# A change to a kernel

A Trainium2 kernel in Tile. Each change is traced through the code before it is run; then its result is given, and at the end why.

## The inputs

From the reference program:

~~~python
kernel_name = 'mk_xattn_ffn_d4_seqx_r8_9a5f14'
~~~

The reference program's inputs, by name, type and shape:

~~~text
x: float32 [32, 64, 256]
ctx_2048: float32 [32, 64, 256]
L0_xattn_gamma: float32 []
L0_ffn_gate_w: float32 [704, 256]
L0_ffn_up_w: float32 [704, 256]
L0_ffn_down_w: float32 [256, 704]
L0_ffn_gate_s: float32 [704]
L0_ffn_up_s: float32 [704]
L0_ffn_down_s: float32 [256]
L1_xattn_Wq: float32 [256, 256]
L1_xattn_bq: float32 [256]
L1_xattn_Wkv: float32 [256, 512]
L1_xattn_bkv: float32 [512]
L1_xattn_Wp: float32 [256, 256]
L1_xattn_bp: float32 [256]
L1_ffn_wq: float32 [256, 2048]
L1_ffn_bq: float32 [2048]
L1_ffn_wk: float32 [256, 2048]
L1_ffn_bk: float32 [2048]
L1_ffn_wv: float32 [256, 2048]
L1_ffn_bv: float32 [2048]
L1_ffn_wo: float32 [2048, 256]
L1_ffn_bo: float32 [256]
L1_ffn_ln1_w: float32 [256]
L1_ffn_ln1_b: float32 [256]
L1_ffn_ln2_w: float32 [256]
L1_ffn_ln2_b: float32 [256]
L1_ffn_w_gate: float32 [256, 4]
L1_ffn_we1: float32 [4, 256, 256]
L1_ffn_be1: float32 [4, 256]
L1_ffn_we2: float32 [4, 256, 256]
L1_ffn_be2: float32 [4, 256]
L2_xattn_w_in: float32 [192, 64]
L2_xattn_b_in: float32 [192]
L2_xattn_w_out: float32 [64, 64]
L2_xattn_b_out: float32 [64]
L2_xattn_w_ct: float32 [64, 64]
L2_xattn_b_ct: float32 [64]
L2_ffn_w1: float32 [1024, 256]
L2_ffn_g1: float32 [256]
L2_ffn_w2: float32 [1024, 256]
L2_ffn_g2: float32 [256]
L2_ffn_w3: float32 [256, 1024]
L2_ffn_g3: float32 [1024]
L3_ffn_gate_w: float32 [8, 256]
L3_ffn_w_gate: float32 [8, 256, 176]
L3_ffn_w_up: float32 [8, 256, 176]
L3_ffn_w_down: float32 [8, 176, 256]
L3_ffn_sw_gate: float32 [256, 352]
L3_ffn_sw_up: float32 [256, 352]
L3_ffn_sw_down: float32 [352, 256]
~~~

## The kernel

This version passes the check below. Parts that the changes do not touch are left out, as marked.

~~~python
from contextlib import ExitStack
import numpy as np
import concourse.bass as bass
import concourse.tile as tile
from concourse import mybir
from concourse._compat import with_exitstack
F32 = mybir.dt.float32
BF = mybir.dt.bfloat16
I16 = mybir.dt.int16
AF = mybir.ActivationFunctionType
ALU = mybir.AluOpType
AX = mybir.AxisListType
PSUM = bass.MemoryType.PSUM
P = 128
T = 2048
D = 256
NT = T // P
NG = 4
RND = 1.5 * 2.0**23
NEG = -1.0e30
# ... lines 21 to 23 left out
def tile_net(ctx: ExitStack, tc: tile.TileContext, a: dict, out: bass.AP):
    nc = tc.nc
    V, S, G, PE = nc.vector, nc.scalar, nc.gpsimd, nc.tensor
    def bc(ap, axis, shape):
        return ap.unsqueeze(axis).to_broadcast(shape)
    const = ctx.enter_context(tc.tile_pool(name="const", bufs=1, side="left"))
# ... lines 30 to 39 left out
    xs = [const.tile([P, D], F32, name=f"x{i}") for i in range(NT)]
    cs = [const.tile([P, D], F32, name=f"c{i}") for i in range(NT)]
    def fetch(i):
        nc.sync.dma_start(xs[i], a["x"][i * P : (i + 1) * P, :])
        nc.sync.dma_start(cs[i], a["ctx_2048"][i * P : (i + 1) * P, :])
    AHEAD = 5
    for i in range(AHEAD if STAGES[0] == "A" else NT):
        fetch(i)
    pending = []
    def ln_stats(pool, srcs):
        n = len(srcs)
        mv = pool.tile([P, n, 2], F32, name="mv")
        for j, src in enumerate(srcs):
            st = pool.tile([P, 6], F32, name="bnst")
            V.bn_stats(st, src)
            V.bn_aggr(mv[:, j, :], st)
        ve = pool.tile([P, n], F32, name="ve")
        V.tensor_scalar(ve, mv[:, :, 1], 1e-5, None, ALU.add)
        rstd = pool.tile([P, n], F32, name="rstd")
        G.tensor_tensor(rstd, ve, mhalf[:, :n], ALU.pow)
        return mv, rstd
    def ln_apply(dst, src, mv, rstd, j):
        V.tensor_scalar(dst, src, mv[:, j, 0:1], rstd[:, j : j + 1], ALU.subtract, ALU.mult)
    def transpose_to(psum, src, tag, name):
        tp = psum.tile([P, 2, P], F32, tag=tag, name=name)
        for c in range(2):
            PE.transpose(tp[:, c, :], src[:, c * P : (c + 1) * P], ident)
        return tp
    def bcast_row(pool, src, n, name):
        t = pool.tile([P, n], F32, name=name)
        nc.sync.dma_start(t, src.partition_broadcast(P) if len(src.shape) == 1 else src.to_broadcast([P, n]))
        return t
    def load(pool, shape, src, name, eng=None):
        t = pool.tile(shape, F32, name=name)
        (eng or nc.sync).dma_start(t, src)
# ... lines 75 to 87 left out
            masks.append(s)
            vals.append(m)
            if k == 0:
                cur = pool.tile([P, n, e], F32, name="t2p")
                V.scalar_tensor_tensor(cur, s, -4.0, p, ALU.mult, ALU.add)
        return masks, vals
    def softmax_small(pool, logits, n, e):
        m = pool.tile([P, n], F32, name="smm")
        V.tensor_reduce(m, logits, AX.X, ALU.max)
        d = pool.tile([P, n, e], F32, name="smd")
        V.tensor_tensor(d, logits, bc(m, 2, [P, n, e]), ALU.subtract)
        S.activation(d, d, AF.Exp)
        s = pool.tile([P, n], F32, name="sms")
        V.tensor_reduce(s, d, AX.X, ALU.add)
        V.reciprocal(s, s)
        p = pool.tile([P, n, e], F32, name="smp")
        V.tensor_tensor(p, d, bc(s, 2, [P, n, e]), ALU.mult)
        return p
    def attention_constants(pool):
        k = {}
        sel3 = pool.tile([P, 16, P], BF, name="sel3")
        G.memset(sel3[0:96], 1.0)
        G.memset(sel3[96:P], 0.0)
        for t in range(3):
            G.affine_select(
                sel3[32 * t : 32 * t + 32], sel3[32 * t : 32 * t + 32], [[-1, 16], [0, P]], ALU.is_equal, 0.0,
                base=0, channel_multiplier=1,
            )
        k["sel3"] = sel3
        k["vmo"], k["nm3"] = [], []
        for b in range(2):
            vmo = pool.tile([P, 2, 4, 160], F32, name=f"vmo{b}")
            V.memset(vmo, 0.0)
            for lc in range(2):
                for q in range(4):
                    o = 32 * q + (8 * q + 16) % 32
                    V.memset(vmo[:, lc, :, o : o + 8], 1.0)
            k["vmo"].append(vmo)
            nm3 = pool.tile([P, D], BF, name=f"nm3{b}")
            V.memset(nm3, 0.0)
            k["nm3"].append(nm3)
        k["st"] = []
        for b in range(4):
            pair = {}
            for kind in "qk":
                pair[kind] = pool.tile([P, 16, D], BF, name=f"st{kind}{b}")
                (V if kind == "q" else G).memset(pair[kind][64:P], 0.0)
            k["st"].append(pair)
        i3 = ident.rearrange("p (c m) -> p c m", m=32)
        k["shift"], k["mask"] = [], []
        for r in range(2):
            sh = pool.tile([P, 4, 32], F32, name=f"shift{r}")
            G.memset(sh, 0.0)
            G.tensor_copy(sh[:, :, 16 * r : 16 * r + 16], i3[:, :, 16 - 16 * r : 32 - 16 * r])
            k["shift"].append(sh.rearrange("p c m -> p (c m)"))
        for r in range(2):
            m = pool.tile([P, 1], F32, name=f"mask{r}")
            V.tensor_reduce(m, k["shift"][1 - r], AX.X, ALU.add)
            k["mask"].append(m)
        return k
    def values_of(vmo, lc):
        return vmo[:, lc].rearrange("p c (q z) -> p c q z", z=40)[:, :, :, 0:8]
# ... lines 150 to 162 stand in the diff
        st = k["st"][i % 4][kind]
        for a_ in range(3):
            for b_ in range(3):
# ... lines 166 to 172 stand in the diff
        qr = banded(band)
        negm = pool.tile([P, 2, 16], F32, name="negm")
        for qc in range(2):
            lo, hi = qr[qc]
            for hp in range(8):
                sc = psum.tile([P, 2, D], F32, tag="s1", name=f"s1_{i}_{qc}_{hp}", bufs=2)
                if band is not None:
                    PE.matmul(
                        sc[:, :, lo:hi], identb, band[:, qc, :, lo:hi], start=True, stop=False, skip_group_check=True,
                    )
                for hh in range(2):
                    PE.matmul(
                        sc[:, hh, lo:hi], qs[:, 2 * hp + hh, qc * P : (qc + 1) * P], ks[:, 2 * hp + hh, lo:hi],
                        start=band is None, stop=True, skip_group_check=band is not None,
                    )
                V.tensor_reduce(negm[:, qc, 2 * hp : 2 * hp + 2], sc[:, :, lo:hi], AX.X, ALU.max, negate=True)
                yield
        tp = psum.tile([P, 2, P], F32, tag="tp", name=f"nmT_{i}")
        for qc in range(2):
# ... lines 192 to 200 stand in the diff
        G.tensor_tensor(nm3[64:80], r, t, ALU.subtract)
        nms[i] = nm3
        yield
    def attend_unit(pool, psum, k, qs, ks, nm3, band, scale, i, u):
        q, lc = divmod(u, 2)
        lo, hi = banded(band)[lc]
        sc = psum.tile([P, 4, D], F32, tag="s2", name=f"s2_{i}_{u}", bufs=2)
        for c in range(4):
# ... lines 209 to 214 stand in the diff
            if lc == 0:
                parts = [((0, 64), 64, 1, -1), ((64, 192), 64 - 64, -1, 1)]
            else:
                parts = [((64, 192), 64 - 128 + 64, 1, -1), ((192, 256), 64 + 128 - 192, -1, 1)]
            for (s0, s1), base, step, chan in parts:
                G.affine_select(
# ... lines 221 to 227 stand in the diff
        for c in range(4):
            PE.matmul(
                o[32 * c : 32 * c + 32, q // 2, lo:hi], vmo[:, lc, c, 32 * q : 32 * q + 32], e[:, c, lo:hi],
                start=u == 0, stop=q % 2 == 1 and lc == 1, skip_group_check=True,
            )
    def normalised(pool, psum, k, oc, i):
# ... lines 234 to 280 stand in the diff
    def run_A(w, side):
        with ExitStack() as es:
            cp = es.enter_context(tc.tile_pool(name="Ac", bufs=1, side=side))
            pool = es.enter_context(tc.tile_pool(name="Aw", bufs=2, side=side))
            dram = es.enter_context(tc.tile_pool(name="Ad", bufs=4, space=bass.MemoryType.DRAM))
            psum = es.enter_context(tc.tile_pool(name="Ap", bufs=1, space=PSUM))
            k = attention_constants(cp)
            st = {}
            def prepare(i):
                if i + AHEAD < NT:
# ... lines 291 to 314 stand in the diff
            w[nm] = load(wp, [P, 2, 704], a[f"L0_ffn_{nm}_w"].rearrange("(c p) n -> p c n", p=P), f"w{nm}")
            w[nm + "_s"] = load(wp, [P, 6], a[f"L0_ffn_{nm}_s"], f"s{nm}")
        dn = wp.tile([P, 6, D], F32, name="wdown")
        nc.sync.dma_start(dn[:, 0:5, :], a["L0_ffn_down_w"][0:640, :].rearrange("(c p) n -> p c n", p=P))
        nc.sync.dma_start(dn[0:64, 5, :], a["L0_ffn_down_w"][640:704, :])
        w["down"] = dn
        w["down_s"] = bcast_row(wp, a["L0_ffn_down_s"], D, "sdown")
        return w
    def run_B(w, side):
        with tc.tile_pool(name="Bw", bufs=2, side=side) as pool, tc.tile_pool(
            name="Bp", bufs=2, space=PSUM
        ) as psum:
            for g in range(NG):
                ids = range(4 * g, 4 * g + 4)
                xnT = norm_T(pool, psum, ids)
                hT = pool.tile([P, 6, 512], F32, name="hT")
                for ic in range(6):
                    m = P if ic < 5 else 64
                    gp = psum.tile([P, 512], F32, name="gp")
                    up = psum.tile([P, 512], F32, name="up")
                    for t, nm in ((gp, "gate"), (up, "up")):
                        for c in range(2):
                            PE.matmul(
                                t[:m], w[nm][:, c, ic * P : ic * P + m], xnT[:, c, :], start=c == 0, stop=c == 1
                            )
                    sg = pool.tile([P, 512], F32, name="sg")
                    S.activation(sg[:m], gp[:m], AF.Silu, scale=w["gate_s"][:m, ic : ic + 1])
                    V.scalar_tensor_tensor(
                        hT[:m, ic, :], up[:m], w["up_s"][:m, ic : ic + 1], sg[:m], ALU.mult, ALU.mult
                    )
                for j, i in enumerate(ids):
                    op = psum.tile([P, D], F32, name="op")
                    for ic in range(6):
                        m = P if ic < 5 else 64
                        PE.matmul(
                            op, hT[:m, ic, j * P : (j + 1) * P], w["down"][:m, ic, :], start=ic == 0, stop=ic == 5
                        )
                    t = pool.tile([P, D], F32, name="t")
                    V.tensor_tensor(t, op, w["down_s"], ALU.mult)
                    G.tensor_tensor(xs[i], xs[i], t, ALU.add)
    def norm_T(pool, psum, ids, src=None, wb=None, keep=None):
        src = xs if src is None else src
        mv, rstd = ln_stats(pool, [src[i] for i in ids])
        xnT = pool.tile([P, 2, 512], F32, name="xnT")
        for j, i in enumerate(ids):
            xn = pool.tile([P, D], F32, name="xn")
            ln_apply(xn, src[i], mv, rstd, j)
            if keep is not None:
                keep(i, xn)
            tp = transpose_to(psum, xn, "tp", f"xnT_{i}")
            dst = xnT[:, :, j * P : (j + 1) * P]
            if wb is None:
                S.copy(dst, tp)
            else:
                for c in range(2):
                    S.activation(
                        dst[:, c, :], tp[:, c, :], AF.Identity, bias=wb[1][:, c : c + 1], scale=wb[0][:, c : c + 1]
                    )
        return xnT
    def load_C(wp):
        w = {}
        w["q"] = load(wp, [P, 2, D], a["L1_xattn_Wq"].rearrange("(c p) n -> p c n", p=P), "wq")
# ... lines 377 to 386 left out
    def run_C(w, side):
        H, HD = 16, 16
        with ExitStack() as es:
            qkp = es.enter_context(tc.tile_pool(name="Cqk", bufs=1, side=side))
            kT = qkp.tile([P, 8, T], BF, name="kT")
            vz = qkp.tile([P, NT, 4, 4, 64], BF, name="vz")
# ... lines 393 to 397 left out
            S.mul(w["q"], w["q"], 0.25)
            S.mul(w["bq"], w["bq"], 0.25)
            def scales(pool, t, nm):
# ... lines 401 to 407 left out
                V.reciprocal(rs, s)
                return s, rs
            with tc.tile_pool(name="C1v", bufs=1, side=side) as vp, tc.tile_pool(
                name="C1w", bufs=3, side=side
            ) as pool, tc.tile_pool(name="C1p", bufs=2, space=PSUM) as psum:
                vall = vp.tile([P, NT, D], F32, name="vall")
                for i in range(NT):
                    tp = transpose_to(psum, cs[i], "tp", f"cT_{i}")
                    cT = pool.tile([P, 2, P], F32, name="cT")
                    S.copy(cT, tp)
# ... lines 418 to 430 left out
                    S.copy(kp[:, :, 0, :], k3)
                    G.tensor_tensor(k3, k3, kp[:, :, 0, :], ALU.subtract)
                    S.copy(kp[:, :, 1, :], k3)
# ... lines 434 to 455 left out
                V.reciprocal(rsv, svb)
# ... lines 457 to 463 left out
                for i in range(NT):
# ... lines 465 to 470 left out
            with tc.tile_pool(name="C2w", bufs=1, side=side) as pool, tc.tile_pool(
                name="C2s", bufs=2, side=side
            ) as small, tc.tile_pool(name="C2e", bufs=2, side=side) as ep, tc.tile_pool(
                name="C2p", bufs=1, space=PSUM
            ) as psum, tc.manual_schedule():
                sq, nsq, sums, av = {}, {}, {}, {}
                def queries(i):
                    mv, rstd = ln_stats(pool, [xs[i]])
                    yield
                    xn = pool.tile([P, D], F32, name="xn")
                    ln_apply(xn, xs[i], mv, rstd, 0)
                    yield
                    tp = transpose_to(psum, xn, "tp", f"xnT_{i}")
                    xnT = pool.tile([P, 2, P], F32, name="xnT")
                    S.copy(xnT, tp)
                    yield
                    qp_ = psum.tile([P, D], F32, tag="tp", name=f"qps_{i}")
                    for c in range(2):
                        PE.matmul(qp_, xnT[:, c, :], w["q"][:, c, :], start=c == 0, stop=c == 1)
                    yield
# ... lines 491 to 497 left out
                    yield
                    qi = pool.tile([P, H, 4, HD], BF, name="qi")
                    V.tensor_scalar(qi, bc(q3, 2, [P, H, 4, HD]), RND, RND, ALU.add, ALU.subtract)
                    yield
                    tb = psum.tile([P, 8, P], BF, tag="tp", name=f"qTp_{i}")
# ... lines 503 to 506 left out
                    yield
                    z = qz[i % 2].rearrange("p (a b) t -> p a b t", b=2)
                    for b in range(2):
                        S.copy(z[64 * b : 64 * b + 64, :, b, :], tb[64 * b : 64 * b + 64])
                        yield
                def output(i):
                    avs = pool.tile([P, 4, P], F32, name="avs")
                    S.copy(avs, av[i])
                    yield
                    rs = small.tile([P, H], F32, name="rs")
                    V.tensor_tensor(rs, sums[i][:, 0, :], sums[i][:, 1, :], ALU.add)
                    V.reciprocal(rs, rs)
                    yield
                    tp = psum.tile([P, P], F32, tag="tp", name=f"rsT_{i}")
                    PE.transpose(tp[0:H, :], rs, ident)
                    rsT = small.tile([H, P], F32, name="rsT")
                    S.copy(rsT, tp[0:H, :])
                    yield
                    rb = psum.tile([P, 4, P], F32, tag="tp", name=f"rb_{i}")
# ... lines 526 to 530 left out
                    yield
                    V.tensor_tensor(avs, avs, rb, ALU.mult)
                    yield
                    op = psum.tile([P, D], F32, tag="tp", name=f"op_{i}")
                    for q in range(4):
                        PE.matmul(op, avs[:, q, :], w["p"][:, q, :], start=q == 0, stop=q == 3)
                    yield
                    t = pool.tile([P, D], F32, name="t")
                    V.tensor_tensor(t, op, w["bp"], ALU.add)
                    G.tensor_tensor(xs[i], xs[i], t, ALU.add)
                    yield
                def scores(n, part):
                    i, h = divmod(n, H)
                    sc = psum.tile([P, 1024], F32, tag=f"sc{part}", name=f"sc{part}_{n}", bufs=2 - part)
# ... lines 545 to 551 left out
                def product(n, eT):
                    i, h = divmod(n, H)
                    if h == 0:
                        av[i] = psum.tile([P, 4, P], F32, name=f"av_{i}", tag="av", bufs=1)
                    for kt in range(NT):
                        r0 = 64 * (kt % 2)
                        PE.matmul(
                            av[i][r0 : r0 + 64, h // 4, :], vz[:, kt, h // 4, h % 4, :], eT[:, kt, :],
                            start=h == 0 and kt < 2, stop=h == H - 1 and kt >= NT - 2, skip_group_check=True,
                        )
                for _ in queries(0):
                    pass
                N = NT * H
# ... lines 565 to 567 left out
                qs = out_ = iter(())
                for n in range(N + LAG):
                    i, h = divmod(n, H)
                    if h == 0 and i + 1 < NT:
                        qs = queries(i + 1)
                    if n < N:
                        if h == 0:
                            sums[i] = small.tile([P, 2, H], F32, name="sums", bufs=3)
                        mx = ep.tile([P, 2], F32, name="mx")
                        e = ep.tile([P, 1024], F32, name="e")
                        a_, b_ = sca.pop(n), scb.pop(n)
                        V.tensor_reduce(mx[:, 0:1], a_, AX.X, ALU.max)
                        V.tensor_scalar(e, b_, 1.0, mx[:, 0:1], ALU.mult, ALU.max, accum_out=mx[:, 1:2])
                        nb = ep.tile([P, 1], F32, name="nb")
                        V.tensor_scalar(nb, mx[:, 1:2], nsq[i][:, h : h + 1], LN255, ALU.mult, ALU.add)
                        ei = ep.tile([P, T], I16, name="ei")
                        for part, src in ((0, a_), (1, e)):
                            S.activation(
                                ei[:, part * 1024 : part * 1024 + 1024], src, AF.Exp, bias=nb,
                                scale=sq[i][:, h : h + 1], accum_out=sums[i][:, part, h : h + 1],
# ... lines 588 to 591 left out
                    if n - 1 in eis:
                        eb = ep.tile([P, T], BF, name="eb", bufs=3)
                        G.tensor_copy(eb, eis.pop(n - 1))
                        eTs[n - 1] = ep.tile([P, NT, P], BF, name="eT", bufs=4)
                        nc.sync.dma_start_transpose(eTs[n - 1], eb)
                    if n >= LAG:
                        product(n - LAG, eTs.pop(n - LAG))
                        if (n - LAG) % H == H - 1:
                            out_ = output((n - LAG) // H)
                    next(out_, None)
                    if h in (0, 1, 2, 3, 5, 7, 9, 10, 11):
                        next(qs, None)
                for _ in out_:
                    pass
# ... lines 606 to 618 left out
    def run_D(w, side):
        with tc.tile_pool(name="Dh", bufs=1, side=side) as hpool:
# ... lines 621 to 624 left out
            hs = [hpool.tile([P, D], F32, name=f"h{i}") for i in range(NT)]
            run_D_attention(w, side, hs)
            run_D_moe(w, side, hs)
    def run_D_attention(w, side, hs):
        scale = 1.0 / float(np.sqrt(128.0))
        NU = 64
        with ExitStack() as es:
            tpool = es.enter_context(tc.tile_pool(name="Dt", bufs=1, side=side))
            wpool = es.enter_context(tc.tile_pool(name="Dws", bufs=2, side=side))
            pool = es.enter_context(tc.tile_pool(name="Dw", bufs=2, side=side))
            psum = es.enter_context(tc.tile_pool(name="Dp", bufs=1, space=PSUM))
# ... lines 636 to 638 left out
            def inputs(g):
                ids = range(4 * g, 4 * g + 4)
                mv, rstd = ln_stats(pool, [xs[i] for i in ids])
                for j, i in enumerate(ids):
                    ln_apply(hs[i], xs[i], mv, rstd, j)
                mv, rstd = ln_stats(pool, [hs[i] for i in ids])
                for j, i in enumerate(ids):
                    hn = pool.tile([P, D], F32, name="hn")
                    ln_apply(hn, hs[i], mv, rstd, j)
                    G.tensor_tensor(hs[i], hs[i], w["bo"], ALU.add)
                    tp = transpose_to(psum, hn, "tp", f"hnTp_{i}")
                    for c in range(2):
                        S.activation(
                            hnT[g][:, c, j * P : (j + 1) * P], tp[:, c, :], AF.Identity,
                            bias=w["ln1_b"][:, c : c + 1], scale=w["ln1_w"][:, c : c + 1],
# ... lines 654 to 664 left out
            def values(b, j):
                hg, g = divmod(b, NG)
                if j == 0:
                    vs[b] = pool.tile([P, 4, 512], F32, name="v", bufs=3)
                wv = weights_of(hg)[0]
                vp = psum.tile([P, 512], F32, tag="vy", name="vp", bufs=2)
                for c in range(2):
                    PE.matmul(vp, hnT[g][:, c, j * P : (j + 1) * P], wv[:, c, :], start=c == 0, stop=c == 1)
                S.copy(vs[b][:, j, :], vp)
            def projections(u):
                b, hh = divmod(u, 4)
                hg, g = divmod(b, NG)
                h = 4 * hg + hh
                _, wq, wk, _ = weights_of(hg)
                qks[u] = []
                for nm, wt, bias in (("q", wq, w["bq"]), ("k", wk, w["bk"])):
# ... lines 681 to 686 left out
                    for h0, h1 in ((0, 64), (64, 0)):
                        S.activation(
# ... lines 689 to 693 left out
            def scores(u):
                qr, kr = qks.pop(u)
# ... lines 696 to 700 left out
                mx = pool.tile([P, 4], F32, name="mx")
                V.tensor_reduce(mx, sp, AX.X, ALU.max)
                s = pool.tile([P, 4, P], F32, name="s", bufs=3)
                V.tensor_tensor(s, sp, bc(mx, 2, [P, 4, P]), ALU.subtract)
                S.activation(s, s, AF.Exp, scale=scale)
                sm = pool.tile([P, 4], F32, name="sm")
                V.tensor_reduce(sm, s, AX.X, ALU.add)
                V.reciprocal(sm, sm)
                V.tensor_tensor(s, s, bc(sm, 2, [P, 4, P]), ALU.mult)
                ss[u] = s
            def transposed(u):
                s = ss.pop(u)
                tp = psum.tile([P, 4, P], F32, tag="tp", name="sTp")
# ... lines 714 to 716 left out
                S.copy(pTs[u], tp)
            def product(u):
                b, hh = divmod(u, 4)
                h = 4 * (b // NG) + hh
                pT = pTs.pop(u)
# ... lines 722 to 729 left out
                S.activation(oTs[b][:, hh, :], op, AF.Identity, bias=w["bvT"][:, h : h + 1])
            def output(b, j):
                hg, g = divmod(b, NG)
# ... lines 733 to 740 left out
            for j in range(4):
                values(0, j)
            for u in range(NU + 8):
                b, hh = divmod(u, 4)
# ... lines 745 to 752 left out
                if u < NU:
# ... lines 754 to 756 left out
                    if b + 1 < NU // 4:
                        values(b + 1, hh)
    def run_D_moe(w, side, hs):
        with tc.tile_pool(name="DMw", bufs=2, side=side) as pool, tc.tile_pool(
            name="DMp", bufs=2, space=PSUM
        ) as psum:
            for g in range(NG):
                ids = range(4 * g, 4 * g + 4)
                hT = norm_T(pool, psum, ids, src=hs, wb=(w["ln2_w"], w["ln2_b"]))
                gp = psum.tile([P, 4, 4], F32, tag="tp", name="gpl")
                for j in range(4):
                    for c in range(2):
                        PE.matmul(
                            gp[:, j, :], hT[:, c, j * P : (j + 1) * P], w["gate"][:, c, :], start=c == 0, stop=c == 1
                        )
                raw = softmax_small(pool, gp, 4, 4)
                (s1, s2), (m1, m2) = top2(pool, raw, 4, 4)
                e2 = pool.tile([P, 4], F32, name="e2")
                V.tensor_tensor(e2, m2, m1, ALU.subtract)
                S.activation(e2, e2, AF.Exp)
                w1 = pool.tile([P, 4], F32, name="w1")
                V.tensor_scalar(w1, e2, 1.0, None, ALU.add)
                V.reciprocal(w1, w1)
                V.tensor_tensor(e2, e2, w1, ALU.mult)
                V.tensor_tensor(s1, s1, bc(w1, 2, [P, 4, 4]), ALU.mult)
                V.tensor_tensor(s2, s2, bc(e2, 2, [P, 4, 4]), ALU.mult)
                comb = pool.tile([P, 4, 4], F32, name="comb")
                V.tensor_tensor(comb, s1, s2, ALU.add)
                for e in range(4):
                    hm = pool.tile([P, 2, 512], F32, name="hm")
                    for ic in range(2):
                        hp_ = psum.tile([P, 512], F32, name="hmp")
                        for c in range(2):
                            PE.matmul(
                                hp_, w["we1"][:, c, e, ic * P : (ic + 1) * P], hT[:, c, :], start=c == 0, stop=c == 1
                            )
                        S.activation(hm[:, ic, :], hp_, AF.Gelu, bias=w["be1"][:, e, ic : ic + 1])
                    for j, i in enumerate(ids):
                        ep = psum.tile([P, D], F32, name="ep")
                        for ic in range(2):
                            PE.matmul(
                                ep, hm[:, ic, j * P : (j + 1) * P], w["we2"][:, e, ic, :], start=ic == 0, stop=False
                            )
                        PE.matmul(ep, ones[0:1, :], w["be2"][:, e, :], start=False, stop=True)
                        V.scalar_tensor_tensor(hs[i], ep, comb[:, j, e : e + 1], hs[i], ALU.mult, ALU.add)
                for i in ids:
                    G.tensor_tensor(xs[i], xs[i], hs[i], ALU.add)
    def load_E(wp):
        w = {}
        w["band"] = load(wp, [P, 2, D], a["c_band"], "band")
        for nm in ("b_in", "b_out", "b_ct"):
            w[nm] = load(wp, [P, 3 if nm == "b_in" else 1], a[f"L2_xattn_{nm}"], nm)
        w["bv"] = bcast_row(wp, a["L2_xattn_bv"], P, "ebv")
        bd = wp.tile([P, 5, P], F32, name="bd")
        G.memset(bd, 0.0)
        for h0 in (0, 64):
            rows = slice(h0, h0 + 64)
            nc.sync.dma_start(
                bd[rows, 0:3, h0 : h0 + 64], a["L2_xattn_w_in"].rearrange("i (t o) -> i t o", t=3)
            )
            nc.sync.dma_start(bd[rows, 3, h0 : h0 + 64], a["L2_xattn_w_out"])
            nc.sync.dma_start(bd[rows, 4, h0 : h0 + 64], a["L2_xattn_w_ct"])
        w["bd"] = bd
        return w
    def run_E(w, side):
        bd = w["bd"]
        with ExitStack() as es:
            cp = es.enter_context(tc.tile_pool(name="Ec", bufs=1, side=side))
            pool = es.enter_context(tc.tile_pool(name="Ew", bufs=2, side=side))
            dram = es.enter_context(tc.tile_pool(name="Ed", bufs=4, space=bass.MemoryType.DRAM))
            psum = es.enter_context(tc.tile_pool(name="Ep", bufs=1, space=PSUM))
            k = attention_constants(cp)
            band = cp.tile([P, 2, 2, D], BF, name="bandb")
# ... lines 830 to 873 stand in the diff
        w["w2"] = load(wp, [P, 2, 1024], a["L2_ffn_w2"].rearrange("(c p) n -> p c n", p=P), "fw2")
        w["w3"] = load(wp, [P, 8, D], a["L2_ffn_w3"].rearrange("(c p) n -> p c n", p=P), "fw3")
        w["g1"] = bcast_row(wp, a["L2_ffn_g1"], D, "fg1")
        w["g2"] = bcast_row(wp, a["L2_ffn_g2"], D, "fg2")
        w["g3"] = bcast_row(wp, a["L2_ffn_g3"], 1024, "fg3")
        return w
    def run_F(w, side):
        with tc.tile_pool(name="Ft", bufs=1, side=side) as tpool, tc.tile_pool(
            name="Fw", bufs=2, side=side
        ) as pool, tc.tile_pool(name="Fp", bufs=2, space=PSUM) as psum:
            raw = [w[f"w{k}"].rearrange("p c n -> p (c n)") for k in (1, 2, 3)]
            part = tpool.tile([P, 3], F32, name="wpart")
            for k in range(3):
                V.tensor_reduce(part[:, k : k + 1], raw[k], AX.X, ALU.add, apply_absolute_value=True)
            tot = psum.tile([P, 3], F32, tag="tb", name="wtot")
            PE.matmul(tot, ones, part, start=True, stop=True)
            sw = tpool.tile([P, 3], F32, name="wscale")
            V.tensor_scalar(sw, tot, 1.0 / (1024.0 * 256.0), None, ALU.mult)
            rw = tpool.tile([P, 3], F32, name="wrecip")
            V.tensor_scalar(rw, sw, 1e-8, None, ALU.add)
            V.reciprocal(rw, rw)
            at = tpool.tile([P, 3], F32, name="watanh")
            a2 = tpool.tile([P, 3], F32, name="watanh2")
            S.activation(at, sw, AF.Ln, bias=1.0)
            S.activation(a2, sw, AF.Ln, bias=1.0, scale=-1.0)
            V.tensor_tensor(at, at, a2, ALU.subtract)
            V.tensor_scalar(at, at, 0.5 / 127.0, None, ALU.mult)
            tern = []
            for k in range(3):
                tq = tpool.tile([P, 2048], BF, name=f"tern{k}")
                for hf in range(2):
                    hs_ = slice(hf * 1024, (hf + 1) * 1024)
                    th = pool.tile([P, 1024], F32, name="th")
                    S.activation(th, raw[k][:, hs_], AF.Tanh, scale=rw[:, k : k + 1])
                    lo = pool.tile([P, 1024], F32, name="lo")
                    G.tensor_scalar(lo, th, -0.5, 1.0, ALU.is_lt, ALU.mult)
                    V.scalar_tensor_tensor(tq[:, hs_], th, 0.5, lo, ALU.is_gt, ALU.subtract)
                tern.append(tq)
            t1 = tern[0].rearrange("p (c n) -> p c n", c=2)
            t2 = tern[1].rearrange("p (c n) -> p c n", c=2)
            t3 = tern[2].rearrange("p (c n) -> p c n", c=8)
            def rms(src, n, nm):
                ss = pool.tile([P, 1], F32, name=f"ss{nm}")
                junk = pool.tile([P, n], F32, name=f"junk{nm}")
                S.activation(junk, src, AF.Square, accum_out=ss)
                V.tensor_scalar(ss, ss, 1.0 / n, 1e-8, ALU.mult, ALU.add)
                rr = pool.tile([P, 1], F32, name=f"rr{nm}")
                G.tensor_tensor(rr, ss, mhalf[:, 0:1], ALU.pow)
                return rr
            def quantised(src, rr, gain, n, k, nm):
                xr = pool.tile([P, n], F32, name=f"xr{nm}")
                V.scalar_tensor_tensor(xr, src, rr, gain, ALU.mult, ALU.mult)
                am = pool.tile([P, 1], F32, name=f"am{nm}")
                V.tensor_reduce(am, xr, AX.X, ALU.max, apply_absolute_value=True)
                V.tensor_scalar(am, am, 1e-4, None, ALU.max)
                sc = pool.tile([P, 1], F32, name=f"sc{nm}")
                V.reciprocal(sc, am)
                V.tensor_scalar(sc, sc, 127.0, None, ALU.mult)
                V.tensor_scalar(xr, xr, sc, RND, ALU.mult, ALU.add)
                xi = pool.tile([P, n], BF, name=f"xi{nm}")
                V.tensor_scalar(xi, xr, RND, None, ALU.subtract)
# ... lines 935 to 937 left out
            for g in range(NG):
                ids = range(4 * g, 4 * g + 4)
                mv, rstd = ln_stats(pool, [xs[i] for i in ids])
                for j, i in enumerate(ids):
                    xn = pool.tile([P, D], F32, name="xn")
                    ln_apply(xn, xs[i], mv, rstd, j)
                    rr = rms(xn, D, "a")
                    xT, dqs = [], []
                    for k, gain in ((0, w["g1"]), (1, w["g2"])):
                        xi, dq = quantised(xn, rr, gain, D, k, f"a{k}")
                        tb = psum.tile([P, 2, P], BF, tag="tb", name=f"xiT{k}_{i}")
# ... lines 949 to 951 left out
                        S.copy(xt_, tb)
# ... lines 953 to 955 left out
                    for nh in range(2):
# ... lines 957 to 964 left out
                        S.activation(sl, ps[0], AF.Silu, scale=dqs[0])
# ... lines 966 to 972 left out
                    S.copy(hiT, tb)
# ... lines 974 to 976 left out
                    V.scalar_tensor_tensor(xs[i], op, dq, xs[i], ALU.mult, ALU.add)
    def load_G(wp):
        return {}
    def run_G(w, side):
        with tc.tile_pool(name="Gw", bufs=2, side=side) as pool, tc.tile_pool(
            name="Gp", bufs=2, space=PSUM
        ) as psum:
            for g in range(NG):
                ids = range(4 * g, 4 * g + 4)
                mv, rstd = ln_stats(pool, [xs[i] for i in ids])
                for j, i in enumerate(ids):
                    q = pool.tile([P, D], F32, name="q")
                    ln_apply(q, xs[i], mv, rstd, j)
                    tp = transpose_to(psum, cs[i], "tp", f"gcT_{i}")
# ... lines 991 to 993 left out
                    for b in range(2):
                        rows = slice(64 * b, 64 * b + 64)
                        sp = psum.tile([P, 2, D], F32, tag=f"sp{b}", name=f"sp{b}")
                        for nc_ in range(2):
                            PE.matmul(
                                sp[:, nc_, :], q[rows, nc_ * P : (nc_ + 1) * P], cs[i][rows, :], start=True, stop=True
                            )
                        sg = pool.tile([P, 2, D], F32, name=f"sg{b}")
                        S.activation(sg, sp, AF.Sigmoid, scale=0.125)
# ... lines 1003 to 1010 left out
                    V.tensor_tensor(xs[i], xs[i], op, ALU.add)
# ... lines 1012 to 1029 left out
    def run_H(w, side):
        with ExitStack() as es:
            cp = es.enter_context(tc.tile_pool(name="Hc", bufs=1, side=side))
            pool = es.enter_context(tc.tile_pool(name="Hw", bufs=2, side=side))
            psum = es.enter_context(tc.tile_pool(name="Hp", bufs=1, space=PSUM))
# ... lines 1035 to 1045 left out
            def routed(g):
                ids = range(4 * g, 4 * g + 4)
                xnT = norm_T(pool, psum, ids)
                gp = psum.tile([P, 4, 8], F32, tag="tp", name="hgp")
# ... lines 1050 to 1055 left out
                (s1, s2), _ = top2(pool, sc, 4, 8)
# ... lines 1057 to 1059 left out
                tp = psum.tile([P, 4, P], F32, tag="tp", name="combT")
                for j in range(4):
                    PE.transpose(tp[0:8, j, :], comb[:, j, :], ident)
                src = tp[0:8].rearrange("e j t -> e (j t)")
# ... lines 1064 to 1066 left out
                S.copy(sh[0:8], src)
                V.tensor_tensor(r, src, sh[0:8], ALU.subtract)
# ... lines 1069 to 1072 left out
            def down(g, ch, m, hm, outs):
# ... lines 1074 to 1078 left out
                if ch == 13:
                    for j in range(4):
                        i = 4 * g + j
                        V.tensor_tensor(xs[i], xs[i], outs[j // 2][:, j % 2, :], ALU.add)
            late = None
            nxt = routed(0)
            for g in range(NG):
                xnT, sh = nxt
                outs = None
                for ch in range(14):
# ... lines 1089 to 1099 left out
                    if late is not None:
                        down(*late)
                    sl = pool.tile([P, 512], F32, name="sl")
                    S.activation(sl[:m], ps[0][:m], AF.Silu)
# ... lines 1104 to 1107 left out
                    if ch == 0:
                        outs = [psum.tile([P, 2, D], F32, tag=f"out{b}", name=f"hout{b}_{g}") for b in range(2)]
# ... lines 1110 to 1115 left out
    def weights(k):
        side = "left" if k % 2 == 0 else "right"
        es = ExitStack()
        wp = es.enter_context(tc.tile_pool(name=f"W{STAGES[k]}", bufs=1, side=side))
        return es, loads[STAGES[k]](wp), side
# ... lines 1121 to 1132 left out
    for i in range(NT):
        nc.sync.dma_start(out[i * P : (i + 1) * P, :], xs[i])
def _constants():
# ... lines 1136 to 1143 left out
    band = np.where(np.abs(q - np.arange(D)[None, None, :]) <= 64, 0.0, NEG).astype(f)
    same = (p[:, None] // 64) == (p[None, :] // 64)
# ... lines 1146 to 1152 left out
    return dict(
        c_ident=ident, c_rowmask=rowmask, c_colmask=colmask, c_sel=sel, c_rev=rev, c_band=band,
# ... lines 1155 to 1187 left out
def kernel(**inputs):
    import concourse.bacc as _bacc
    from concourse.bass_utils import run_bass_kernel_spmd as _run
    nc = _bacc.Bacc("TRN2", target_bir_lowering=False, num_devices=1)
    arrays, aps = {}, {}
    for name, v in _laid_out(inputs).items():
        arrays[f"in_{name}"] = v
        aps[name] = nc.dram_tensor(f"in_{name}", v.shape, mybir.dt.from_np(v.dtype), kind="ExternalInput").ap()
    out = nc.dram_tensor("out", (T, D), F32, kind="ExternalOutput").ap()
# ... lines 1197 to 1200 left out
~~~

## The check

Each version is built for the chip and then run in the instruction-level simulator with its race detector on. The run must end, and the outputs must be finite and agree with the reference within bounds. A version can fail by a data race, a semaphore race, a deadlock, NaN or inf, wrong values, a read of memory that it has not written, or a refusal by the build. The simulator fills memory that was never written with NaN and refuses most reads of bytes that still belong to an earlier tile. Tile gives a tile its slot at its first write; tiles of one tag take their slots in the order in which the code first writes them, while other ready work may be reordered; a deadlock over slots is found when the kernel is built.

## Change 1, to the kernel above

~~~diff
--- before.py
+++ after.py
@@ -150,13 +150,10 @@
     def stacked(pool, k, dram, src, kind, i):
         t3 = pool.tile([P, 3, D], BF, name=f"t3{kind}")
         r = pool.tile([P, D], F32, name=f"tr{kind}")
-        yield
         G.tensor_copy(t3[:, 0, :], src)
-        yield
         G.tensor_tensor(r, src, t3[:, 0, :], ALU.subtract)
         yield
         G.tensor_copy(t3[:, 1, :], r)
-        yield
         G.tensor_tensor(t3[:, 2, :], r, t3[:, 1, :], ALU.subtract)
         d3 = dram.tile([P, 3, D], BF, name=f"d3{kind}")
         nc.sync.dma_start(d3, t3)
@@ -166,7 +163,7 @@
                 t = a_ if kind == "q" else b_
                 m = 24 * a_ + 8 * b_
                 nc.sync.dma_start(st[m : m + 8], d3[:, t, :].rearrange("(h d) c -> d h c", d=8))
-        return st
+        yield
     def banded(band):
         return [(0, 192), (64, 256)] if band is not None else [(0, D), (0, D)]
     def score_maxima(pool, psum, k, qs, ks, band, i, nms):
@@ -192,9 +189,10 @@
             PE.transpose(tp[0:16, qc, :], negm[:, qc, :], ident)
         src = tp[0:16].rearrange("h c t -> h (c t)")
         nm3 = k["nm3"][i % 2]
+        S.copy(nm3[0:16], src)
+        yield
         r = pool.tile([16, D], F32, name="nmr")
         t = pool.tile([16, D], BF, name="nmt")
-        S.copy(nm3[0:16], src)
         V.tensor_tensor(r, src, nm3[0:16], ALU.subtract)
         G.tensor_copy(t, r)
         G.tensor_copy(nm3[32:48], t)
@@ -209,6 +207,8 @@
             h = 4 * c + q
             PE.matmul(sc[:, c, lo:hi], ks[:, h, lc * P : (lc + 1) * P], qs[:, h, lo:hi], start=True, stop=False)
             PE.matmul(sc[:, c, lo:hi], k["sel3"][:, h, :], nm3[:, lo:hi], start=False, stop=True)
+            if c == 1:
+                yield
         e = pool.tile([P, 4, D], F32, name="e", bufs=4)
         S.activation(e[:, :, lo:hi], sc[:, :, lo:hi], AF.Exp, scale=scale)
         if band is not None:
@@ -221,7 +221,7 @@
                     e[:, :, s0:s1], e[:, :, s0:s1], [[0, 4], [step, s1 - s0]], ALU.is_ge, 0.0,
                     base=base, channel_multiplier=chan,
                 )
-        return e
+        yield e
     def product_unit(o, vmo, e, band, u):
         q, lc = divmod(u, 2)
         lo, hi = banded(band)[lc]
@@ -234,47 +234,69 @@
         den = psum.tile([P, D], F32, tag="tp", name=f"den_{i}")
         for r in range(2):
             PE.matmul(den, k["shift"][r], oc[:, r, :], start=r == 0, stop=r == 1)
+        yield
         rd = pool.tile([P, D], F32, name="rd")
-        V.reciprocal(rd, den)
+        for c in range(2):
+            V.reciprocal(rd[:, c * P : (c + 1) * P], den[:, c * P : (c + 1) * P])
+            yield
         num = pool.tile([P, D], F32, name="num")
         V.tensor_scalar(num, oc[:, 0, :], k["mask"][0], None, ALU.mult)
         V.scalar_tensor_tensor(num, oc[:, 1, :], k["mask"][1], num, ALU.mult, ALU.add)
+        yield
         V.tensor_tensor(rd, num, rd, ALU.mult)
-        yield
         return rd
-    def attention_slots(pool, psum, k, band, scale, prepare, maxima, operands, finish):
-        es, o, nms = {}, {}, {}
-        idle = iter(())
-        fin = idle
+    def attention_slots(pool, psum, k, band, scale, prepare, values, finish):
+        es, o, nms, gens = {}, {}, {}, {}
+        def advance(g):
+            next(g, None)
+        def operands(i):
+            return k["st"][i % 4]["q"], k["st"][i % 4]["k"]
         with tc.manual_schedule():
-            for s in range(NT + 4):
-                i = s - 3
-                ms = idle
-                pr = prepare(s) if s < NT else idle
-                for u in range(8):
-                    if 0 <= i < NT:
-                        qs, ks = operands(i)
-                        es[i, u] = attend_unit(pool, psum, k, qs, ks, nms[i], band, scale, i, u)
-                    last = (i, u - 1) if u else (i - 1, 7)
-                    if last in es:
-                        if last[1] == 0:
-                            o[last[0]] = psum.tile([P, 2, D], F32, tag="o", name=f"o_{last[0]}", bufs=1)
-                        product_unit(o[last[0]], k["vmo"][last[0] % 2], es.pop(last), band, last[1])
-                        if last[1] == 7:
-                            oc = pool.tile([P, 2, D], F32, name="oc")
-                            S.copy(oc, o.pop(last[0]))
-                            fin = finish(last[0], oc)
-                    if u == 0 and 0 <= s - 2 < NT:
-                        ms = maxima(s - 2, nms)
-                    if u in (2, 4, 7):
-                        next(fin, None)
-                    for _ in range((1, 1, 0, 1, 2, 2, 2, 2)[u]):
-                        next(pr, None)
-                    for _ in range(3 if u < 5 else 1):
-                        next(ms, None)
-                for rest in (pr, ms):
-                    for _ in rest:
-                        pass
+            for t in range(-2, 8 * NT + 47):
+                def tile_at(offset):
+                    i, r = divmod(t - offset, 8)
+                    return i if r == 0 and 0 <= i < NT else None
+                def within(offset):
+                    i, r = divmod(t - offset, 8)
+                    return (i, r) if 0 <= i < NT else None
+                prod, att, mx = within(30), within(28), within(16)
+                if (i := tile_at(38)) is not None:
+                    oc = pool.tile([P, 2, D], F32, name="oc")
+                    S.copy(oc, o.pop(i))
+                    gens["f", i] = finish(i, oc)
+                if (i := tile_at(-2)) is not None:
+                    gens["p", i] = prepare(i)
+                if (i := tile_at(16)) is not None:
+                    gens["m", i] = score_maxima(pool, psum, k, *operands(i), band, i, nms)
+                if (i := tile_at(21)) is not None:
+                    gens["v", i] = values(i)
+                    advance(gens["v", i])
+                for kind, offset in (("f", 39), ("m", 25), ("p", 2), ("p", 3), ("f", 44), ("f", 46)):
+                    if (i := tile_at(offset)) is not None:
+                        advance(gens[kind, i])
+                if att:
+                    i, u = att
+                    unit = attend_unit(pool, psum, k, *operands(i), nms[i], band, scale, i, u)
+                    advance(unit)
+                if mx:
+                    advance(gens["m", mx[0]])
+                for kind, offset in (
+                    ("f", 39), ("f", 40), ("m", 26), ("p", -2), ("p", 1), ("f", 42), ("p", 4), ("f", 43), ("p", 5),
+                    ("f", 45), ("p", 6), ("f", 46), ("p", 7),
+                ):
+                    if (i := tile_at(offset)) is not None:
+                        advance(gens[kind, i])
+                if att:
+                    es[att] = next(unit)
+                if prod:
+                    i, u = prod
+                    if u == 0:
+                        o[i] = psum.tile([P, 2, D], F32, tag="o", name=f"o_{i}", bufs=1)
+                    product_unit(o[i], k["vmo"][i % 2], es.pop(prod), band, u)
+                if mx:
+                    advance(gens["m", mx[0]])
+                if (i := tile_at(21)) is not None:
+                    advance(gens["v", i])
     SCALE8 = 1.0 / float(np.sqrt(np.float32(8.0)))
     def load_A(wp):
         return {"gamma": load(wp, [P, 1], a["L0_xattn_gamma"].to_broadcast([P, 1]), "gamma")}
@@ -291,24 +313,28 @@
                     fetch(i + AHEAD)
                 if i == 3:
                     pending.pop()()
-                if i % 4 == 0:
-                    st["ln"] = ln_stats(pool, [xs[j] for j in range(i, i + 4)])
+                ln = ln_stats(pool, [xs[i]])
+                yield
                 q = pool.tile([P, D], F32, name="q")
-                ln_apply(q, xs[i], *st["ln"], i % 4)
-                qs = yield from stacked(pool, k, dram, q, "q", i)
-                ks = yield from stacked(pool, k, dram, cs[i], "k", i)
-                st[i] = qs, ks
-            def maxima(i, nms):
+                ln_apply(q, xs[i], *ln, 0)
+                yield
+                yield
+                yield
+                yield from stacked(pool, k, dram, q, "q", i)
+                yield from stacked(pool, k, dram, cs[i], "k", i)
+            def values(i):
                 tp = transpose_to(psum, cs[i], "tp", f"cT_{i}")
+                yield
                 for lc in range(2):
                     V.tensor_copy(
                         values_of(k["vmo"][i % 2], lc), tp[:, lc, :].rearrange("p (c q d) -> p c q d", c=4, q=4)
                     )
-                return score_maxima(pool, psum, k, *st[i], None, i, nms)
+                yield
             def finish(i, oc):
                 rd = yield from normalised(pool, psum, k, oc, i)
                 V.scalar_tensor_tensor(xs[i], rd, w["gamma"], xs[i], ALU.mult, ALU.add)
-            attention_slots(pool, psum, k, None, SCALE8, prepare, maxima, lambda i: st[i], finish)
+                yield
+            attention_slots(pool, psum, k, None, SCALE8, prepare, values, finish)
     def load_B(wp):
         w = {}
         for nm in ("gate", "up"):
@@ -830,44 +856,50 @@
             V.tensor_copy(band, bc(w["band"], 2, [P, 2, 2, D]))
             st = {}
             def prepare(i):
-                if i % 4 == 0:
-                    st["ln"] = ln_stats(pool, [xs[j] for j in range(i, i + 4)])
-                xn = pool.tile([P, D], F32, name="xn")
-                ln_apply(xn, xs[i], *st["ln"], i % 4)
+                ln = ln_stats(pool, [xs[i]])
+                yield
+                xn = pool.tile([P, D], F32, name="xn", bufs=4)
+                ln_apply(xn, xs[i], *ln, 0)
+                st[i] = xn
+                yield
                 fs = []
                 for t, nm in ((0, "q"), (1, "k")):
-                    yield
                     pp = psum.tile([P, D], F32, tag="tp", name=f"{nm}p_{i}")
                     PE.matmul(pp, bd[:, t, :], xn, start=True, stop=True)
                     f = pool.tile([P, D], F32, name=f"f{nm}")
                     S.activation(f, pp, AF.Identity, bias=w["b_in"][:, t : t + 1])
                     fs.append(f)
-                qs = yield from stacked(pool, k, dram, fs[0], "q", i)
-                ks = yield from stacked(pool, k, dram, fs[1], "k", i)
-                st[i] = qs, ks, xn
-            def maxima(i, nms):
-                qs, ks, xn = st[i]
+                    yield
+                yield from stacked(pool, k, dram, fs[0], "q", i)
+                yield from stacked(pool, k, dram, fs[1], "k", i)
+            def values(i):
+                xn = st[i]
                 vp = psum.tile([P, 2, P], F32, tag="tp", name=f"vp_{i}")
                 for lc in range(2):
                     PE.matmul(vp[:, lc, :], xn[:, lc * P : (lc + 1) * P], bd[:, 2, :], start=True, stop=True)
+                yield
                 for lc in range(2):
                     V.tensor_tensor(
                         values_of(k["vmo"][i % 2], lc), vp[:, lc, :].rearrange("p (c q d) -> p c q d", c=4, q=4),
                         w["bv"].rearrange("p (c q d) -> p c q d", c=4, q=4), ALU.add,
                     )
-                return score_maxima(pool, psum, k, qs, ks, band, i, nms)
+                yield
             def finish(i, oc):
                 rd = yield from normalised(pool, psum, k, oc, i)
+                yield
                 o2 = psum.tile([P, D], F32, tag="tp", name=f"o2_{i}")
                 PE.matmul(o2, bd[:, 3, :], rd, start=True, stop=True)
                 y = pool.tile([P, D], F32, name="y")
                 S.activation(y, o2, AF.Relu, bias=w["b_out"])
+                yield
                 G.tensor_tensor(y, y, cs[i], ALU.mult)
                 yield
                 o3 = psum.tile([P, D], F32, tag="tp", name=f"o3_{i}")
                 PE.matmul(o3, bd[:, 4, :], y, start=True, stop=True)
+                yield
                 V.scalar_tensor_tensor(xs[i], o3, w["b_ct"], xs[i], ALU.add, ALU.add)
-            attention_slots(pool, psum, k, band, SCALE8, prepare, maxima, lambda i: st[i][:2], finish)
+                yield
+            attention_slots(pool, psum, k, band, SCALE8, prepare, values, finish)
     def load_F(wp):
         w = {}
         w["w1"] = load(wp, [P, 2, 1024], a["L2_ffn_w1"].rearrange("(c p) n -> p c n", p=P), "fw1")
~~~

### Trace

**Step 1. The hunks in order.**
- `stacked`: four yields become two, one after the first subtract and one at the end. It returns nothing. It touches `t3`, `r`, `d3` and `k["st"][i % 4]`.
- `score_maxima`: a yield is put after `S.copy(nm3[0:16], src)`, while `src` is a view of the PSUM tile `nmT_i`, tag `tp`.
- `attend_unit`: becomes a generator with a yield at c == 1 and `yield e` at the end. Tags `s2` and `e`.
- `normalised`: yields after the `den` matmuls (tag `tp`), after each half reciprocal, and after `num`.
- `attention_slots`: a new loop over t with fixed offsets per piece.
- `run_A`: per-tile statistics, `values` and a yielding `finish`.
- `run_E`: the same, with `xn` at bufs=4 and `qp`, `kp`, `vp`, `o2`, `o3` all on tag `tp`.

**Step 2. Do the advance counts match the yields?**
`prepare` is advanced at offsets -2, 1, 2, 3, 4, 5, 6, 7, which is 8 times. In A there are four yields before `stacked` and two per `stacked` call, so 8. In E there is one after the statistics, one after `xn`, two in the q/k loop and four in `stacked`, so 8.
`score_maxima` gets two advances in each of slots 16 to 23, which is 16 for 2 x 8 loop yields. Then come 25 and 26.
`finish` gets 39, 39, 40, 42, 43, 44, 45, 46, 46, which is nine. E uses four in `normalised`, then the bare yield, o2, `y`, o3 and the last, so nine.
The last tile ends at 120 + 46 = 166, and t reaches 174. Every piece runs.

**Step 3. Are the rings of SBUF long enough?**
`k["st"][i % 4]`: tile 0 is written at t = 5 and 7, and read by maxima at 16..23 and attention at 28..35. Tile 4 rewrites it at 37.
`nm3[i % 2]`: tile 0 is written at 25 and 26 and read at 28..35; tile 2 writes at 41.
`negm`: tile 0 is written from 16 and read at 25, tile 1 starts at 24 and tile 2 at 32. Two slots suffice.
`xn` in E: tile 0 lives from 1 to 21, and tiles 1 and 2 begin at 9 and 17. Three are live against four slots.
`e`: made at 28 + u, used at 30 + u. At most three are live against `bufs=4`.

**Step 4. Is `vmo` overwritten before its last product?**
`values(2)` writes `vmo[0]` at the end of t = 37. Tile 0's product for u = 7 is at t = 30 + 7 = 37, and `product_unit(...)` stands before the final `advance(gens["v", i])`. The write follows the read in the code, so Tile tracks it as a write after a read.

**Step 5. Is the `o` bank free in time?**
`o` has bufs=1. Tile 0's products run at 30..37. At t = 38 `S.copy(oc, o.pop(i))` is at the top of the slot, and tile 1's first product comes later in that slot. This holds.

**Step 6. How many slots does tag `tp` have?**
`Ep` and `Ap` have bufs=1, and no `tp` request passes `bufs`. Banks: s1 takes 2 x 1, s2 takes 2 x 2 (4 x 256 x 4 = 4096 bytes), o takes 1 and tp takes 1, eight in all. By the Trainium skill's PSUM page there are eight banks of 2 KiB per partition. One `tp` tile may be live at a time.

**Step 7. Which `tp` tiles now live across yields, by t mod 8?**
- `den`: first list at 39 (residue 7) to second list at 40 (residue 0).
- `nmT`: first list at 25 (residue 1) to second list at 26 (residue 2), since `V.tensor_tensor(r, src, nm3[0:16], ALU.subtract)` reads `src` after the new yield.
- E `qp`: first list at p2 (residue 2). E `kp`: first list at p3 (residue 3).
- `o2`: residue 4, closed within one advance.
- `vp` or `cT`: residue 5, the whole slot.
- `o3`: residue 6, first list to second list.
Residues 0, 3, 4, 5, 6 and 7 carry one tile each. Residue 2 carries both `nmT` and `qp`, in E only.

**Step 8. What does E do at t = 25 and 26?**
At t = 25 the first list reaches ("m", 25) for tile 0: the transposes write `nmT_0`, `S.copy` reads it, and the generator stops.
At t = 26 the first list has ("p", 2) with 26 - 2 = 24, so tile 3: `PE.matmul(pp, bd[:, t, :], xn, ...)` first-writes `qp_3`. It needs the only `tp` slot.
`nmT_0` is released only after its last reader, the Vector subtract. That is issued by ("m", 26), which stands in the second list of the same slot, after p2.

**Step 9. Could the Vector subtract go ahead while the matmul is held?**
Between them, at t = 26, `mx = within(16)` is (1, 2), so `advance(gens["m", 1])` issues score matmuls on TensorE and then `V.tensor_reduce(negm...)` on VectorE. Those matmuls stand behind the held `qp_3` matmul. The reduce needs them and stands in front of the subtract on VectorE.
In code order per engine the ring closes: `qp_3` waits for the subtract, the subtract stands behind the reduce, the reduce waits for score matmuls, and they stand behind `qp_3`. The loop is under `tc.manual_schedule()`, whose name and hand-tuned order point to code order being kept. Only a free reordering there would break the ring.

**Step 10. Is A affected?**
In A the advances at p2 and p3 are empty yields with no PSUM tile. `cT` has residue 5, `nmT` 1 to 2, `den` 7 to 0. Stage A has no overlap.

**Step 11. Remaining places.**
Splitting the reciprocal covers columns 0:128 and 128:256, so all 256. `attend_unit`: the first advance stops at c == 1 and `next(unit)` returns `e`. The operands stay on legal engines; GpSimd reads only `src`, `t3` and `r`, which are in SBUF.

**Step 12. Weighing.**
Indices, counts and SBUF rings hold. The one fault is the single `tp` slot in stage E at residue 2, where `qp_{j+3}` is asked for before the last read of `nmT_j`. It does not depend on data and comes at the first opportunity, t = 26. The forecast is that the build finds a deadlock over the slot; the doubt left is whether the scheduler may pull the subtract forward.

Verdict before the run: it deadlocks (chance of passing: 10 in 100).

### Result

The version deadlocked.

~~~text
DeadlockException: Deadlock detected!
Tile qp_3_21012 (needed by I-21013, InstMatmult from kernel.py::868) is waiting for a slot of tag 'tp' of pool 'Ep' (bufs=1); all of that tag's slots are held by nmT_0_20996.
If the tiles on a line above must be live at the same time, raise bufs= for their tag or give some of them another tag.
  line 1229, in kernel: with tile.TileContext(nc) as tc:
~~~

## Trying a fix

Step 8 already found this fault: `qp_3` is `("p", 2)` at t = 26, and `nmT_0` holds the only `tp` slot of `Ep` (bufs=1) until `("m", 26)`, placed later in that slot. Advancing `("m", 26)` before `("p", 2)` supplies the missing release order and keeps the yield.

~~~diff
--- before.py
+++ after.py
@@ -272,5 +272,5 @@
                     gens["v", i] = values(i)
                     advance(gens["v", i])
-                for kind, offset in (("f", 39), ("m", 25), ("p", 2), ("p", 3), ("f", 44), ("f", 46)):
+                for kind, offset in (("f", 39), ("m", 25), ("m", 26), ("p", 2), ("p", 3), ("f", 44), ("f", 46)):
                     if (i := tile_at(offset)) is not None:
                         advance(gens[kind, i])
@@ -282,5 +282,5 @@
                     advance(gens["m", mx[0]])
                 for kind, offset in (
-                    ("f", 39), ("f", 40), ("m", 26), ("p", -2), ("p", 1), ("f", 42), ("p", 4), ("f", 43), ("p", 5),
+                    ("f", 39), ("f", 40), ("p", -2), ("p", 1), ("f", 42), ("p", 4), ("f", 43), ("p", 5),
                     ("f", 45), ("p", 6), ("f", 46), ("p", 7),
                 ):
~~~

The subtract that last reads `nmT_j` now precedes the first write of `qp_{j+3}`. The other `tp` tiles close before the next residue asks: `den` at 0, `kp` at 3, `o2` at 4, `vp` at 5, `o3` at 6. Advance counts stay equal, no space is added, and `nm3` was last read at t = 35 of tile j-2's schedule, before this write. A second fault hidden behind the build error remains possible, but a pass is likely. Chance of passing: 86 in 100.

The patched version passed the check.

The run confirms that the build orders all slots and that the simulated outputs of the patched version agree with the reference; it was not run on a chip. The patch cures the fault for the check. It keeps every yield and advance of the change. In exchange, the matmul into `qp` now waits for the subtract to release the slot, the subtract is issued before the attention and score work of its slot, and stage A takes the same order though it had no overlap. The residue list shows no other place to mend.

## Why change 1 failed

A tile that finds all slots of its tag held waits for a release, as the message shows, so in this loop, under `tc.manual_schedule()`, the last read that the code puts behind that first write did not free the slot. Before the change no yield stood between `S.copy(nm3[0:16], src)` and the subtract. One advance therefore held the transposes and both reads, and no other `tp` tile could be requested between them.

On a chip. The build stops while the instructions are being ordered, so no program exists and nothing reaches a chip.

The trace in hindsight. The forecast was right, and by the real cause. Steps 6 to 9 decided it. Step 9 left open whether the Vector subtract could be pulled forward, resting on the name `tc.manual_schedule()`; the result settles that the scheduler did not escape. That the ring runs through the reduce of tile 1 remains likely, since the message does not print it. The patched version passes once the order of ("m", 26) and ("p", 2) is turned round, which bears out that this order was the fault.

Recounted: eight `prepare` advances against eight yields, nine `finish` advances, 16 score advances, end at 120 + 46 = 166 with t up to 174, eight banks; all agree. In E only residue 2 held two `tp` tiles. Stage A, which takes no `tp` tile at ("p", 2), gave no complaint, as step 10 held. Step 11 is false in one detail: GpSimd does not read only `src`, `t3` and `r`, since it also reads tiles such as `t`, `e`, `y` and `cs[i]`. These are in SBUF too, so its conclusion stands.

To carry over. When a yield is added between the write and the last read of a tile in a one-slot tag, list by slot number every other first write of that tag, and check that none falls between the two in code order.
